# A change to a kernel

A Trainium2 kernel in raw Bass. Each change is traced through the code before it is run; then its result is given, and at the end why.

## The inputs

The reference program's inputs, by name, type and shape:

~~~text
L0_attn_query: float32 [1, 4096, 256]
L0_attn_Wq: float32 [256, 256]
L0_attn_bq: float32 [256]
L0_attn_Wk: float32 [256, 256]
L0_attn_bk: float32 [256]
L0_attn_Wv: float32 [256, 256]
L0_attn_bv: float32 [256]
L0_attn_Wo: float32 [256, 256]
L0_attn_bo: float32 [256]
L0_attn_gq: float32 [256]
L0_attn_betaq: float32 [256]
L0_attn_gk: float32 [256]
L0_attn_betak: float32 [256]
L0_attn_gv: float32 [256]
L0_attn_betav: float32 [256]
L0_attn_go: float32 [256]
L0_attn_betao: float32 [256]
L0_attn_scale: float32 []
L0_ffn_scale: float32 [256]
L0_ffn_centroids: float32 [8, 256]
L0_ffn_up_w: float32 [8, 256, 1024]
L0_ffn_down_w: float32 [8, 512, 256]
~~~

## The kernel

This version passes the check below. Parts that the changes do not touch are left out, as marked.

~~~python
from contextlib import ExitStack
import concourse.bass as bass
from concourse import mybir
ALU = mybir.AluOpType
ACT = mybir.ActivationFunctionType
AX = mybir.AxisListType
F32 = mybir.dt.float32
F32R = mybir.dt.float32r
BF16 = mybir.dt.bfloat16
I32 = mybir.dt.int32
U16 = mybir.dt.uint16
P = 128
N = 4096
D = 256
DC = D // P
NT = N // P
E = 8
HID = 512
HC = HID // P
ST = NT + E - 1
PAD = 16
CH = 4
CT = CH * P
NCH = NT // CH
YW = 3 * D + E
ROWA = 2 * D + 1
LN_EPS = 1e-5
RMS_EPS = 1e-6
G_, B_, BETA_, FS_, SCALE_ = 0, 8, 16, 24, 26
NV = 27
C_NEAR, C_TRI, C_PICK, C_SCAN, C_HEAD, C_SUM, C_END = 0, 384, 640, 896, 1024, 1152, 1280
SPLITS = {4: [(0, 0), (0, 1), (1, 0)], 5: [(1, 1), (5, 0)], 6: [(6, 0), (7, 0), (2, 0)],
          7: [(2, 1), (3, 0), (3, 1)], 8: [(4, 0), (4, 1), (5, 1)], 9: [(6, 1), (7, 1)]}
SPLIT_ORDER = [unit for c in sorted(SPLITS) for unit in SPLITS[c]]
def build(nc, x, wq, wk, wv, wo, vectors, centroids, up_w, down_w, consts, blocks, eye, out):
    with ExitStack() as ctx:
        sem = lambda name: ctx.enter_context(nc.semaphore(name))
        block_arena = [(nc.sbuf_base + 63) // 64 * 64]
        def place(name, shape, dt, at=None):
            size = 4 if dt in (F32, F32R, I32) else 2
            for n in shape[1:]:
                size *= n
            size = (size + 31) // 32 * 32
            if at is None:
                at = block_arena[0]
                block_arena[0] += size
            return nc.alloc_sbuf_tensor_at(name, shape, dt, offset=at), at
# ... lines 48 to 53 left out
        w_raw, _ = place("w_raw", [P, 4, DC, D], F32, at=at_down)
        w_cen, _ = place("w_cen", [P, DC, YW + D], F32, at=at_down + 12288)
        sgn_row, _ = place("sgn_row", [P, 4, D], F32, at=at_down + 26880)
        up_hi, at_hi = place("up_hi", [P, E, DC, 2 * HID], F32R)
# ... lines 58 to 71 left out
        b_row, _ = place("b_row", [P, 4 * D], BF16)
        b_pick, _ = place("b_pick", [P, P], BF16)
        at_xh = [at_hi, at_hi + 1024]
        at_xl = [at_hi + 2048, at_hi + 3072]
        x_hi = [place(f"x_hi{k}", [P, DC, P], F32R, at=at_xh[k])[0] for k in range(2)]
        x_lo = [place(f"x_lo{k}", [P, DC, P], F32R, at=at_xl[k])[0] for k in range(2)]
# ... lines 78 to 84 left out
        xn, at_xn = zip(*[place(f"xn{k}", [P, D + 2], F32) for k in range(4)])
        ident, _ = place("ident", [P, P], F32)
# ... lines 87 to 107 left out
        dots, _ = place("dots", [P, NT, E + 1], F32, at=at_hi + 6912)
# ... lines 109 to 134 left out
        thr2, _ = place("thr2", [P, 2], F32)
        row_a = [place(f"row_a{k}", [P, ROWA], F32, at=at_xn[2 * k] if k < 2 else None)[0] for k in range(4)]
        row_s = [place(f"row_s{k}", [P, D], BF16)[0] for k in range(4)]
        over = [at_w]
        def over_weights(name, n, shape, dt=F32):
            made = []
            for k in range(n):
                made.append(place(f"{name}{k}", shape, dt, at=over[0])[0])
                over[0] += 4 * shape[1] * (shape[2] if len(shape) > 2 else 1)
            return made
        e_xh, e_xl = over_weights("e_xh", 2, [P, DC, P], F32R), over_weights("e_xl", 2, [P, DC, P], F32R)
        e_hh = over_weights("e_hh", 2, [P, HC, P], F32R)
        e_o = over_weights("e_o", 4, [P, D])
        e_hl = over_weights("e_hl", 2, [P, HC, P], F32R)
        e_h, e_z = over_weights("e_h", 2, [P, HID]), over_weights("e_z", 2, [P, D])
        (d_hi,), (d_lo,) = over_weights("d_hi", 1, [P, HC, D], F32R), over_weights("d_lo", 1, [P, HC, D], F32R)
        assert over[0] <= at_w_end, (over[0], at_w_end)
        assert block_arena[0] <= nc.sbuf_usable_end, (block_arena[0], nc.sbuf_usable_end)
        bank = [ctx.enter_context(nc.psum_tensor(f"bank{k}", [P, 512], F32)) for k in range(8)]
        rows_a = nc.dram_tensor("rows_a", (N, ROWA), F32, kind="Internal").ap()
        rows_s = nc.dram_tensor("rows_s", (N, D), BF16, kind="Internal").ap()
        slots = nc.dram_tensor("slots", (ST * P, 1), I32, kind="Internal").ap()
        near = cst[:, C_NEAR:C_TRI]
        tri = cst[:, C_TRI:C_PICK].rearrange("p (a b) -> p a b", a=2)
        pick = cst[:, C_PICK:C_SCAN]
        scan_tri = cst[:, C_SCAN:C_HEAD]
        head = cst[:, C_HEAD:C_SUM]
        sum_rows = cst[:, C_SUM:C_END]
        ld_w = [sem(f"ld_w{p}") for p in range(4)]
        ld_c, ld_t, ld_b, x_loaded = sem("ld_c"), sem("ld_t"), sem("ld_b"), sem("x_loaded")
        x_copied, up_loaded, down_loaded = sem("x_copied"), sem("up_loaded"), sem("down_loaded")
        consts_set = sem("consts_set")
# ... lines 167 to 174 left out
        out_n, neg_made, rows_clear = sem("out_n"), sem("neg_made"), sem("rows_clear")
        stats_done, rstd_done, xn_done, rms_put = sem("stats_done"), sem("rstd_done"), sem("xn_done"), sem("rms_put")
        xt_done, hi_done, lo_done = sem("xt_done"), sem("hi_done"), sem("lo_done")
        row_put = [sem(f"row_put{k}") for k in range(4)]
        qk_done, v_done, squared, rs_done = sem("qk_done"), sem("v_done"), sem("squared"), sem("rs_done")
        spiked, dots_done, var_n, st_n = sem("spiked"), sem("dots_done"), sem("var_n"), sem("st_n")
        inv_n, nx_done, table_read = sem("inv_n"), sem("nx_done"), sem("table_read")
        sums_done, qt_done, qt_kept = sem("sums_done"), sem("qt_done"), sem("qt_kept")
        hot_done, ranks_done, pos_done, none_put, id_put, ids_back = (
            sem("hot_done"), sem("ranks_done"), sem("pos_done"), sem("none_put"), sem("id_put"), sem("ids_back"))
# ... lines 185 to 194 left out
        eht_done, eht_kept, down_done, z_done, g_done, sg_done, o_done = (
            sem("eht_done"), sem("eht_kept"), sem("down_done"), sem("z_done"), sem("g_done"), sem("sg_done"), sem("o_done"))
        def after(eng, s, count):
            if not isinstance(count, int) or count > 0:
                eng.wait_ge(s, count)
        def tile_of(buffer, t):
            return buffer[:, bass.ds(t, 1), :].rearrange("p a n -> p (a n)")
        def chain(eng, s):
            count = [0]
            def step(ins):
                count[0] += 1
                ins.then_inc(s, 1)
                eng.wait_ge(s, count[0])
            return step
        block = ctx.enter_context(nc.Block())
        @block.sync
        def _(sp):
            for p, w in enumerate((wq, wk, wv, wo)):
                sp.dma_start(w_raw[:, p, :, :], w.rearrange("(c p) n -> p c n", p=P)).then_inc(ld_w[p], 16)
            for g in range(NT // 4):
                if g:
                    sp.wait_ge(x_loaded, 16 * g)
                sp.dma_start(xs[:, 4 * g:4 * g + 4, :],
                             x[512 * g:512 * g + 512, :].rearrange("(t p) n -> p t n", p=P)).then_inc(x_loaded, 16)
            sp.wait_ge(none_made, 1)
            sp.dma_start(slots.rearrange("(s p) a -> s (p a)", p=P), none[:, :]).then_inc(none_put, 16)
            sp.wait_ge(setup_done, 1)
            sp.wait_ge(b_kept, 1)
            for t in range(NT):
                sp.wait_ge(rms_put, t + 1)
                sp.dma_start(rows_a[t * P:(t + 1) * P, 0:D + 1], xn[t % 4][:, 0:D + 1]).then_inc(row_put[t % 4], 16)
                if t == NT // 2:
                    sp.dma_start(blk_tab[:, :].bitcast(U16), blocks).then_inc(ld_b, 16)
# ... lines 228 to 249 left out
        def _(pe):
# ... lines 251 to 259 left out
            for p in range(4):
                pe.wait_ge(ld_w[p], 16)
                for ic in range(DC):
                    for oc in range(DC):
                        last = pe.transpose(bank[p][:, ic * D + oc * P:ic * D + (oc + 1) * P],
                                            w_raw[:, p, oc, ic * P:(ic + 1) * P], ident[:, :])
                last.then_inc(w_turned, 1)
            def rows_from(cols, where):
                for n in range(8):
                    last = pe.matmul(bank[where + n // 4][:, n % 4 * P:(n % 4 + 1) * P],
                                     cols[:, n:n + 1].broadcast_to([P, P]), ident[:, :], start=True, stop=True)
                last.then_inc(rows_made, 1)
            pe.wait_ge(cols_made, 1)
# ... lines 273 to 276 left out
            for c in range(DC):
                pe.matmul(bank[7][:, c * P:(c + 1) * P], vc[:, FS_ + c:FS_ + c + 1].broadcast_to([P, P]),
                          ident[:, :], start=True, stop=True)
            for c in range(DC):
                last = pe.matmul(bank[7][:, D:D + E], ones32[:, :], small[:, 64 + E * c:64 + E * c + E],
# ... lines 282 to 286 left out
            for n in range(8):
                for part in range(3):
                    last = pe.matmul(bank[4 + n // 4][32 * part:32 * part + 32, n % 4 * P:(n % 4 + 1) * P],
                                     b16[:, 8 * part + n:8 * part + n + 1].broadcast_to([P, 32]), ident16[:, :],
                                     start=True, stop=True)
            last.then_inc(rows_made, 1)
            pe.wait_ge(w_centred, 1)
            pe.wait_ge(ny_kept, 2)
            pe.wait_ge(ld_t, 16)
            def transpose_x(k, i):
                t, s = k + 4 * i, k % 2
                pe.wait_ge(xn_done, t + 1)
                for c in range(DC):
                    last = pe.transpose(bank[s][:, c * P:(c + 1) * P], xn[k % 4][:, c * P:(c + 1) * P], ident[:, :])
                last.then_inc(xt_done, 1)
            def project(k, i):
                t, s = k + 4 * i, k % 2
                if k == 0:
                    pe.wait_ge(setup_done, 1)
                    pe.wait_ge(b_kept, 1)
                pe.wait_ge(lo_done, t + 1)
                for b, c0, c1, done in ((2 + s, 0, 2 * D, qk_done), (4 + s, 2 * D, YW, v_done)):
                    if done is qk_done:
                        after(pe, spiked, 3 * (t - 1) - 1)
                    else:
                        after(pe, dots_done, t - 1)
                    first = True
                    for left, right in ((x_hi, w_hi), (x_hi, w_lo), (x_lo, w_hi)):
                        for c in range(DC):
                            pe.matmul(bank[b][:, 0:c1 - c0], left[s][:, c, :], right[:, c, c0:c1],
                                      start=first, stop=False)
                            first = False
                    cb = min(c1, 3 * D)
                    pe.matmul(bank[b][:, 0:cb - c0], b_pick[0:96, :], b_row[0:96, c0:cb],
                              start=False, stop=True).then_inc(done, 1)
            def accumulate(k, i):
                t = k + 4 * i
                pe.wait_ge(spiked, 3 * (t + 1))
                after(pe, qt_kept, t)
                for c in range(DC):
                    last = pe.transpose(bank[7][:, 64 * c:64 * c + 64].bitcast(BF16),
                                        tile_of(q_sp, t)[:, c * P:(c + 1) * P], ident16[:, :])
                last.then_inc(qt_done, 1)
                for c in range(DC):
                    pe.matmul(bank[6][:, c * P:(c + 1) * P], tile_of(k_sp, t)[:, c * P:(c + 1) * P],
                              tile_of(v_sp, t + PAD)[:, c * P:(c + 1) * P], start=False, stop=False,
                              skip_group_check=True)
                pe.matmul(bank[6][:, D:2 * D], pick[:, bass.ds(4 * t, P)], tile_of(v_sp, t + PAD),
                          start=False, stop=False, skip_group_check=True).then_inc(sums_done, 1)
            def step_a(k, i):
                if k < NT:
                    transpose_x(k, i)
                if 0 <= k - 1 < NT:
                    project(k - 1, i)
                if 0 <= k - 3 < NT:
                    accumulate(k - 3, i)
            for k in range(4):
                step_a(k, 0)
            with pe.Fori(0, NT // 4 - 1) as i:
                for k in range(4, 8):
                    step_a(k, i)
            for k in range(NT, NT + 3):
                step_a(k, 0)
            pe.wait_ge(pads_cleared, 1)
            def attend_near(k, i, h):
                c, ps, hs = k + 2 * i, bank[h], slice(h * P, (h + 1) * P)
                after(pe, at_spiked, DC * (c - 1) + h + 1)
                for b in range(CH):
                    for n, d in enumerate((2, 4, 8, 16)):
                        for side in range(2):
                            at = PAD + b + (d if side else -d)
                            pe.matmul(ps[:, b * P:(b + 1) * P], tile_of(v_sp, CH * c + at)[:, hs],
                                      tri[:, side, :], start=(b == 0 and n == 0 and side == 0), stop=False)
                for j in range(-1, CH + 1):
                    a, b = max(0, j - 1), min(CH, j + 2)
                    pe.matmul(ps[:, a * P:b * P], tile_of(v_sp, CH * c + (PAD + j))[:, hs],
                              near[:, (a - j + 1) * P:(b - j + 1) * P], start=False, stop=False)
            def attend_sums(k, i, h):
                c, ps, hs = k + 2 * i, bank[h], slice(h * P, (h + 1) * P)
                pe.matmul(ps[:, :], sc16[:, hs], blk_tab[:, bass.ds(c * CT, CT)], start=False, stop=False)
                for part in (m_hi, m_lo):
                    last = pe.matmul(ps[:, :], part[:, hs], q_t[:, h, bass.ds(c * CT, CT)], start=False,
                                     stop=(part is m_lo))
                last.then_inc(at_done, 1)
            def attend(k, i):
                for h in range(DC):
                    attend_near(k, i, h)
                    attend_sums(k, i, h)
            def project_out(k, i):
                c, s = k + 2 * i, k % 2
                pe.wait_ge(at_spiked, DC * (c + 1))
                for pair in range(2):
                    ps = bank[2 + 2 * s + pair]
                    after(pe, s_made, CH * (c - 2) + 2 * pair + 2)
                    for n in range(2):
                        tl = 2 * pair + n
                        o = ps[:, n * D:(n + 1) * D]
                        for m, w in enumerate((wo_hi, wo_lo)):
# ... lines 385 to 389 left out
            pe.wait_ge(m_done, 1)
            pe.wait_ge(qt_kept, NT)
            pe.matmul(bank[7][:, 0:D], sum_rows, sc16[:, :], start=True, stop=True).then_inc(sv_done, 1)
            for h in range(DC):
# ... lines 394 to 417 left out
            def turn_rows(k, i):
                s = k + 4 * i
                pe.wait_ge(got_a[k % 4], 16 * (k // 4 + i + 1))
                after(pe, ext_kept, s)
                for c in range(DC):
                    last = pe.transpose(bank[7][:, c * P:(c + 1) * P], row_a[k % 4][:, c * P:(c + 1) * P], ident[:, :])
                last.then_inc(ext_done, 1)
            def turn_hidden(k, i):
                s = k + 4 * i
                if k == 0:
                    pe.wait_ge(s_made, NT)
                pe.wait_ge(act_done, s + 1)
                after(pe, eht_kept, s)
                for c in range(HC):
                    last = pe.transpose(bank[5][:, c * P:(c + 1) * P], e_h[k % 2][:, c * P:(c + 1) * P], ident[:, :])
                last.then_inc(eht_done, 1)
# ... lines 434 to 450 left out
            def expert_down(k, i):
                s = k + 4 * i
                after(pe, z_done, s - 1)
                for n, (left, w) in enumerate(((e_hh, d_hi), (e_hl, d_hi), (e_hh, d_lo))):
                    if n == 0:
                        pe.wait_ge(d_high, s + 1)
                        pe.wait_ge(hid_high, s + 1)
                    else:
                        pe.wait_ge((eht_kept, d_low)[n - 1], s + 1)
                    for c in range(HC):
                        last = pe.matmul(bank[k % 2][:, 0:D], left[k % 2][:, c, :], w[:, c, :],
                                         start=(n == 0 and c == 0), stop=(n == 2 and c == HC - 1))
                last.then_inc(down_done, 1)
            def step_c(k, i):
                if k < ST:
                    e = pe.value_load(expert[0:1, bass.ds(k + 4 * i, 1)], min_val=0, max_val=E - 1)
                    turn_rows(k, i)
                if 0 <= k - 2 < ST:
                    expert_down(k - 2, i)
                if 0 <= k - 1 < ST:
                    turn_hidden(k - 1, i)
                if k < ST:
                    expert_up(k, i, e)
            pe.wait_ge(pos_done, 2)
            for k in range(4):
                step_c(k, 0)
            with pe.Fori(0, (ST - 4) // 4) as i:
                for k in range(4, 8):
                    step_c(k, i)
            for k in range(ST // 4 * 4, ST + 2):
                step_c(k, 0)
        @block.scalar
        def _(act):
            act.dma_start(ident[:, :], eye).then_inc(ld_c, 16)
            act.dma_start(vec_raw[:, :], vectors).then_inc(ld_c, 16)
            act.dma_start(cen_raw[:, :], centroids).then_inc(ld_c, 16)
            act.dma_start(cst[:, :].bitcast(U16), consts).then_inc(ld_t, 16)
            act.wait_ge(consts_set, 5)
            act.activation(junk[0][:, 0:1], ones16[:, 0:1], ACT.Silu).then_inc(table_read, 1)
            def normalize(k, i):
                t = k + 4 * i
                act.wait_ge(rstd_done, k // 2 + 2 * i + 1)
                act.wait_ge(x_loaded, 16 * (k // 4 + i + 1))
                if k >= 4:
                    act.wait_ge(xt_done, t - 3)
                    act.wait_ge(sq_done, t - 3)
                    act.wait_ge(row_put[k % 4], 16 * (k // 4 + i))
                act.activation(xn[k % 4][:, 0:D], tile_of(xs, t), ACT.Identity, bias=nmr[:, bass.ds(t, 1)],
                               scale=inv_std[:, bass.ds(t, 1), 0:1].rearrange("p a b -> p (a b)")).then_inc(xn_done, 1)
            act.wait_ge(rows_made, 1)
            for h in range(2):
                last = act.activation(sgn_row[:, 2 * h:2 * h + 2, :].rearrange("p a n -> p (a n)"), bank[6 + h][:, :],
                                      ACT.Copy)
            last.then_inc(sgn_kept, 1)
            act.wait_ge(rows_made, 2)
            for h in range(2):
                last = act.activation(thr[:, 512 * h:512 * h + 512], bank[4 + h][:, :], ACT.Copy)
            last.then_inc(thr_kept, 1)
            normalize(0, 0)
            act.wait_ge(w_centred, 1)
            act.activation(w_hi[:, :, :], w_cen[:, :, 0:YW], ACT.Copy).then_inc(w_high, 1)
            act.activation(wo_hi[:, :, :], w_cen[:, :, YW:YW + D], ACT.Copy).then_inc(w_high, 1)
            act.wait_ge(rows_made, 3)
            for h in range(2):
                last = act.activation(b_row[0:96, 512 * h:512 * h + 512], bank[4 + h][0:96, :], ACT.Copy)
            last.then_inc(b_kept, 1)
            def step_a(k, i):
                t, s = k + 4 * i, k % 2
                if k < NT:
                    act.wait_ge(xt_done, t + 1)
                    act.activation(x_hi[s][:, :, :], bank[s][:, 0:D].rearrange("p (c n) -> p c n", c=DC),
                                   ACT.Copy).then_inc(hi_done, 1)
                if k + 1 < NT:
                    normalize(k + 1, i)
                if k >= 1:
                    u, su = t - 1, (k - 1) % 2
                    act.wait_ge(qk_done, u + 1)
                    if k == 1:
                        act.wait_ge(table_read, 1)
                    for n in range(3):
                        if n == 2:
                            act.wait_ge(v_done, u + 1)
                        after(act, squared, 3 * (u - 1) + n + 1)
                        src = bank[2 + su][:, n * D:(n + 1) * D] if n < 2 else bank[4 + su][:, 0:D]
                        act.activation(junk[n][:, :], src, ACT.Square,
                                       accum_out=tile_of(ss, u)[:, n:n + 1]).then_inc(squared, 1)
                    act.wait_ge(sq_done, u + 1)
                    after(act, nx_done, u)
                    act.activation(junk[3][:, :], sq[su][:, :], ACT.Square,
                                   accum_out=tile_of(dots, u)[:, E:E + 1]).then_inc(nx_done, 1)
            for k in range(4):
                step_a(k, 0)
            with act.Fori(0, NT // 4 - 2) as i:
                for k in range(4, 8):
                    step_a(k, i)
            for k in range(NT - 4, NT + 1):
                step_a(k, 0)
            def squares_out(k, i):
                c, s = k + 2 * i, k % 2
                for pair in range(2):
                    act.wait_ge(wo_done, 2 * c + pair + 1)
                    for n in range(2):
                        m = 2 * pair + n
                        after(act, wo_sq, CH * (c - 1) + m + 1)
                        act.activation(junk[m][:, :], bank[2 + 2 * s + pair][:, n * D:(n + 1) * D], ACT.Square,
                                       accum_out=ss_out(c, m)).then_inc(wo_sq, 1)
            def ss_out(c, n):
                return ss[:, bass.ds(c * CH + n, 1), 3:4].rearrange("p a b -> p (a b)")
            def high_parts(c):
                for e, half in SPLITS[c]:
                    act.activation(up_hi[:, e, half, :], up_raw[:, e, half, :], ACT.Copy,
                                   scale=vc[:, FS_ + half:FS_ + half + 1]).then_inc(up_high, 1)
# ... lines 563 to 576 left out
            def turned_high(k, i):
                s = k + 4 * i
                act.wait_ge(ext_done, s + 1)
                after(act, up_done, 2 * (s - 1))
                act.activation(e_xh[k % 2][:, :, :], bank[7][:, 0:D].rearrange("p (c n) -> p c n", c=DC),
                               ACT.Copy).then_inc(ext_high, 1)
            turned_high(0, 0)
            high_parts(NCH + 1)
            def step_c(k, i):
# ... lines 586 to 601 left out
                if k < ST:
                    act.wait_ge(up_done, 2 * s + 1)
                    after(act, eht_done, s - 1)
                    act.activation(e_h[b][:, :], bank[3][:, :], ACT.Silu,
                                   scale=row_a[k % 4][:, D:D + 1]).then_inc(gate_done, 1)
            act.wait_ge(down_loaded, 16 * E)
            for k in range(4):
                step_c(k, 0)
            with act.Fori(0, (ST - 4) // 4) as i:
                for k in range(4, 8):
                    step_c(k, i)
# ... lines 613 to 615 left out
        def _(dve):
            V = nc.vector
            step = chain(dve, dve_n)
            for m, val in ((ones32, 1.0), (ones16, 1.0), (mean_w, 1.0 / D), (zeros16, 0.0)):
                V.memset(m[:, :], val).then_inc(consts_set, 1)
            step(V.memset(b_pick[:, :], 0.0))
            for part in range(3):
                last = V.memset(b_pick[32 * part:32 * part + 1, :], 1.0)
            last.then_inc(consts_set, 1)
            def stats(k, i, part):
                t = k + 4 * i
                m, v, into = mv2[:, k % 4, 0:1], mv2[:, k % 4, 1:2], tile_of(var_in, t)
                if part == 0:
                    dve.wait_ge(x_loaded, 16 * (k // 4 + i + 1))
                    V.bn_stats(st6[:, k % 4, :], tile_of(xs, t)).then_inc(st_n, 1)
                if part == 1:
                    dve.wait_ge(st_n, t + 1)
                    dve.sem_inc(dve_passed, 1)
                    V.bn_aggr(mv2[:, k % 4, :], st6[:, k % 4, :]).then_inc(aggr_done, 1)
                if part == 2:
                    dve.wait_ge(aggr_done, t + 1)
                    V.tensor_scalar(into[:, 0:1], v, LN_EPS, None, ALU.add).then_inc(var_n, 1)
                    V.tensor_scalar(neg_mean[:, bass.ds(t, 1)], m, -1.0, None, ALU.mult)
                if part == 3:
                    dve.wait_ge(var_n, t + 1)
                    V.reciprocal(inv_var[:, bass.ds(t, 1)], into[:, 0:1]).then_inc(inv_n, 1)
                if part == 4:
                    dve.wait_ge(inv_n, t + 1)
                    V.tensor_scalar(into[:, 1:2], v, inv_var[:, bass.ds(t, 1)], RMS_EPS, ALU.mult,
                                    ALU.add).then_inc(stats_done, 1)
            def low_part(k, i):
                t, s = k + 4 * i, k % 2
                dve.wait_ge(hi_done, t + 1)
                V.tensor_tensor(x_lo[s][:, :, :], bank[s][:, 0:D].rearrange("p (c n) -> p c n", c=DC),
                                x_hi[s][:, :, :].bitcast(F32), ALU.subtract).then_inc(lo_done, 1)
            dve.wait_ge(vec_turned, 1)
            step(V.tensor_copy(small[:, 48:64], bank[4][:, 64:80]))
            V.tensor_copy(vc[:, :], bank[4][:, 0:NV]).then_inc(vec_kept, 1)
            dve.wait_ge(vec_kept, 1)
            gain, beta = vc[:, G_:G_ + 8], vc[:, BETA_:BETA_ + 8]
            mag, inv, dead = (small[:, 8 * n:8 * n + 8] for n in (1, 2, 4))
            step(V.tensor_scalar(sgn, gain, 0.0, 2.0, ALU.is_ge, ALU.mult))
            step(V.tensor_tensor(small[:, 64:80], small[:, 48:64], small[:, 48:64], ALU.mult))
            V.tensor_scalar(sgn, sgn, -1.0, None, ALU.add).then_inc(cols_made, 1)
            for c in range(DC):
                V.tensor_scalar(w_cen[:, c, 3 * D:YW], small[:, 48 + E * c:56 + E * c],
                                vc[:, FS_ + c:FS_ + c + 1], None, ALU.mult)
            dve.wait_ge(cols_made, 1)
# ... lines 664 to 678 left out
            step(V.tensor_scalar(small[:, 96:104], small[:, 96:104], 1.0 / D, None, ALU.mult))
            for part in range(5):
                for k in range(4):
                    stats(k, 0, part)
            dve.wait_ge(sgn_kept, 1)
            for p in range(4):
                at = p * D if p < 3 else YW
                for c in range(DC):
                    last = V.scalar_tensor_tensor(w_cen[:, c, at:at + D], bank[p][:, c * D:(c + 1) * D],
# ... lines 688 to 695 left out
            step(V.tensor_tensor(bc, bc, sgn, ALU.mult))
            step(V.tensor_copy(ident16[:, :], ident[:, :]))
            for part in range(3):
                last = V.tensor_copy(b16[:, 8 * part:8 * part + 8], bc)
                if part < 2:
                    step(last)
                    step(V.tensor_tensor(bc, bc, b16[:, 8 * part:8 * part + 8], ALU.subtract))
            last.then_inc(cols_made, 1)
            dve.wait_ge(cen_summed, 1)
            V.tensor_copy(fs_row[:, :], bank[7][:, 0:D]).then_inc(ny_kept, 1)
            V.tensor_copy(ny[:, :], bank[7][:, D:D + E]).then_inc(ny_kept, 1)
            dve.wait_ge(w_high, 2)
            V.tensor_tensor(w_lo[:, :, :], w_cen[:, :, 0:YW], w_hi[:, :, :].bitcast(F32), ALU.subtract)
            V.tensor_tensor(wo_lo[:, :, :], w_cen[:, :, YW:YW + D], wo_hi[:, :, :].bitcast(F32),
                            ALU.subtract).then_inc(setup_done, 1)
            low_part(0, 0)
            for part in range(5):
                for k in range(4, 8):
                    stats(k, 0, part)
            dve.wait_ge(thr_kept, 1)
            def spikes(k, i, n):
                t, s = k + 4 * i, k % 2
                r = tile_of(rs, t)
                source = bank[2 + s][:, n * D:(n + 1) * D] if n < 2 else bank[4 + s][:, 0:D]
                V.scalar_tensor_tensor(tile_of((q_sp, k_sp, v_sp)[n], t + (PAD if n == 2 else 0)), source,
                                       r[:, n:n + 1], thr[:, n * D:(n + 1) * D], ALU.mult, ALU.is_ge).then_inc(spiked, 1)
            def keep_dots(k, i):
                V.tensor_copy(tile_of(dots, k + 4 * i)[:, 0:E], bank[4 + k % 2][:, D:D + E]).then_inc(dots_done, 1)
            def keep_qt(k, i):
                t = k + 4 * i
                dve.wait_ge(qt_done, t + 1)
                V.tensor_copy(q_t[:, :, bass.ds(t * P, P)],
                              bank[7][:, 0:P].bitcast(BF16).rearrange("p (c n) -> p c n", c=DC)).then_inc(qt_kept, 1)
            def step_a(k, i, ahead):
                if 0 < k < NT:
                    low_part(k, i)
                if ahead:
                    stats(k + 8, i, 0)
                if ahead:
                    stats(k + 8, i, 1)
                if 0 <= k - 2 < NT:
                    dve.wait_ge(rs_done, k - 1 + 4 * i)
                for n in range(3):
                    if 0 <= k - 2 < NT:
                        spikes(k - 2, i, n)
                    if ahead:
                        stats(k + 8, i, n + 2)
                if 0 <= k - 2 < NT:
                    keep_dots(k - 2, i)
                if 0 <= k - 3 < NT:
                    keep_qt(k - 3, i)
            for k in range(4):
                step_a(k, 0, True)
            with dve.Fori(0, NT // 4 - 3) as i:
                for k in range(4, 8):
                    step_a(k, i, True)
            for k in range(NT - 8, NT + 3):
                step_a(k, 0, False)
            dve.wait_ge(sums_done, NT)
            V.tensor_copy(sc16[:, :], bank[6][:, D:2 * D]).then_inc(m_done, 1)
            dve.wait_ge(sv_done, 1)
            dve.wait_ge(nx_done, NT)
            step(V.tensor_copy(sv_row[:, :], bank[7][:, 0:D]))
            step(V.scalar_tensor_tensor(m_f[:, :], bank[6][:, 0:D], 2.0, sv_row[:, :], ALU.mult, ALU.subtract))
            step(V.tensor_tensor(m_f[:, :].rearrange("p (c n) -> p c n", c=DC),
                                 m_f[:, :].rearrange("p (c n) -> p c n", c=DC),
                                 head.unsqueeze(1).broadcast_to([P, DC, P]), ALU.mult))
            step(V.tensor_copy(m_hi[:, :], m_f[:, :]))
            V.tensor_tensor(m_lo[:, :], m_f[:, :], m_hi[:, :], ALU.subtract).then_inc(m_done, 1)
            over_e = lambda m: m.unsqueeze(2).broadcast_to([P, NT, E])
            over_t = lambda m: m.unsqueeze(1).broadcast_to([P, NT, E])
            A, B, HOT = ra[:, :, :], rb[:, :, :], hot[:, :, :]
            nx, rms = (m.rearrange("p t a -> p (t a)") for m in (dots[:, :, E:E + 1], inv_std[:, :, 1:2]))
            dve.wait_ge(dots_done, NT)
            dve.wait_ge(nx_done, NT)
            dve.wait_ge(tables_made, 4)
            step(V.tensor_tensor(A, dots[:, :, 0:E], over_e(rms), ALU.mult))
            step(V.tensor_tensor(rt[:, 0, :], nx, rms, ALU.mult))
            step(V.tensor_tensor(rt[:, 0, :], rt[:, 0, :], rms, ALU.mult))
# ... lines 775 to 783 left out
            def attention_spikes(k, i):
                c, s = k + 2 * i, k % 2
                after(dve, wo_done, 2 * (c - 1))
                for h in range(DC):
                    dve.wait_ge(at_done, DC * c + h + 1)
                    V.tensor_scalar(a_sp[s][:, h, :], bank[h][:, :], scale, thr2[:, h:h + 1], ALU.mult,
                                    ALU.is_ge).then_inc(at_spiked, 1)
# ... lines 791 to 818 left out
            def output_spikes(k, i):
                c, s = k + 2 * i, k % 2
                if c >= 2:
                    dve.wait_ge(s_put[s], 16 * (c // 2))
                for pair in range(2):
                    dve.wait_ge(wo_rs, 2 * c + pair + 1)
                    for n in range(2):
                        tl = 2 * pair + n
                        V.scalar_tensor_tensor(s_out[s][:, tl, :], bank[2 + 2 * s + pair][:, n * D:(n + 1) * D],
                                               tile_of(rs, c * CH + tl)[:, 3:4], thr[:, 3 * D:4 * D],
                                               ALU.mult, ALU.is_ge).then_inc(s_made, 1)
            def low_parts(c):
                for e, half in SPLITS[c]:
                    dve.wait_ge(up_high, SPLIT_ORDER.index((e, half)) + 1)
                    last = V.scalar_tensor_tensor(up_lo[:, e, half, :], up_raw[:, e, half, :],
                                                  vc[:, FS_ + half:FS_ + half + 1],
                                                  up_hi[:, e, half, :].bitcast(F32), ALU.mult, ALU.subtract)
                    if half == 1:
                        last.then_inc(up_ready, 1)
# ... lines 838 to 845 left out
            def turned_low(k, i):
                s = k + 4 * i
                dve.wait_ge(ext_high, s + 1)
                after(dve, up_done, 2 * (s - 1))
                V.tensor_tensor(e_xl[k % 2][:, :, :], bank[7][:, 0:D].rearrange("p (c n) -> p c n", c=DC),
                                e_xh[k % 2][:, :, :].bitcast(F32), ALU.subtract).then_inc(ext_kept, 1)
# ... lines 852 to 893 left out
        def _(pool):
            G = nc.gpsimd
            step = chain(pool, pool_n)
            def held(s, count):
                after(pool, s, count)
                pool.sem_inc(pool_passed, 1)
# ... lines 900 to 913 left out
            G.tensor_scalar(neg16[:, :], sum_rows[:, 0:2], -16.0, None, ALU.mult).then_inc(neg_made, 1)
            def inverse_stds(pair):
                held(stats_done, 2 * (pair + 1))
                two = bass.ds(2 * pair, 2)
                G.tensor_tensor(inv_std[:, two, :], var_in[:, two, :], half_neg[:, :, :], ALU.pow).then_inc(group_n, 1)
                held(group_n, pair + 1)
                G.tensor_tensor(nmr[:, two], inv_std[:, two, 0:1].rearrange("p a b -> p (a b)"), neg_mean[:, two],
                                ALU.mult).then_inc(rstd_done, 1)
            def put_rms(k, i):
                t = k + 4 * i
                held(xn_done, t + 1)
                G.tensor_copy(xn[k % 4][:, D:D + 1],
                              inv_std[:, bass.ds(t, 1), 1:2].rearrange("p a b -> p (a b)")).then_inc(rms_put, 1)
            def norms(k, i):
                t, s = k + 4 * i, k % 2
                held(squared, 3 * (t + 1))
                held(rs_done, t - 1)
                G.tensor_tensor(pv[:, s, 0:3], tile_of(ss, t)[:, 0:3], eps3[:, :], ALU.add).then_inc(norm_n, 1)
                held(norm_n, t + 1)
                halves = half_neg[:, :, :].rearrange("p a b -> p (a b)")[:, 0:3]
                G.tensor_tensor(tile_of(rs, t)[:, 0:3], pv[:, s, 0:3], halves, ALU.pow).then_inc(rs_done, 1)
            def scaled(k, i):
                t = k + 4 * i
                held(nx_done, t - 1)
                G.tensor_tensor(sq[k % 2][:, :], xn[k % 4][:, 0:D], fs_row[:, :], ALU.mult).then_inc(sq_done, 1)
            def step_a(k, i, ahead):
                if k >= 1:
                    norms(k - 1, i)
                if k < NT:
                    put_rms(k, i)
                    scaled(k, i)
                if ahead and k % 2 == 1:
                    inverse_stds(k // 2 + 2 * i + 3)
            for pair in range(3):
                inverse_stds(pair)
            pool.wait_ge(ny_kept, 2)
            for k in range(4):
                step_a(k, 0, True)
            with pool.Fori(0, NT // 4 - 3) as i:
                for k in range(4, 8):
                    step_a(k, i, True)
            for k in range(NT - 8, NT + 1):
                step_a(k, 0, k < NT - 6)
            def number(c0, c1):
                for t in range(c0, c1):
                    G.indirect_dma_start(slots, bass.IndirectOffsetOnAxis(ap=pos[:, t:t + 1], axis=0),
                                         ids[:, t:t + 1], None, bounds_check=ST * P - 1,
                                         oob_is_err=False).then_inc(id_put, 16)
            def norms_out(k, i):
                c = k + 2 * i
                for pair in range(2):
                    of = lambda buffer: buffer[:, bass.ds(c * CH + 2 * pair, 2), 3:4].rearrange("p a b -> p (a b)")
                    held(wo_sq, CH * c + 2 * pair + 2)
                    held(wo_rs, 2 * c + pair - 1)
                    G.tensor_tensor(pv[:, pair, 0:2], of(ss), eps3[:, 0:2], ALU.add).then_inc(out_n, 1)
                    held(out_n, 2 * c + pair + 1)
                    G.tensor_tensor(of(rs), pv[:, pair, 0:2], half_neg[:, 0, :], ALU.pow).then_inc(wo_rs, 1)
            for k in range(4):
                pool.wait_ge(row_put[k], 16 * NT // 4)
            pool.wait_ge(xt_done, NT)
            for k in range(4):
# ... lines 975 to 977 left out
            def gather_a(k, i):
                s = k + 4 * i
                if k >= 4:
                    held(got_a[k % 4], 16 * (k // 4 + i))
                    held(got_s[k % 4], 16 * (k // 4 + i))
                G.tensor_copy(from_id[k % 4][:, :], slot_id[:, bass.ds(s, 1)]).then_inc(from_n, 1)
                held(from_n, s + 1)
                held(o_done, s - 3)
                G.indirect_dma_start(row_a[k % 4][:, :], None, rows_a,
                                     bass.IndirectOffsetOnAxis(ap=from_id[k % 4][:, :], axis=0),
                                     bounds_check=N - 1, oob_is_err=False).then_inc(got_a[k % 4], 16)
            def gather_s(k):
                G.indirect_dma_start(row_s[k % 4][:, :], None, rows_s,
                                     bass.IndirectOffsetOnAxis(ap=from_id[k % 4][:, :], axis=0),
                                     bounds_check=N - 1, oob_is_err=False).then_inc(got_s[k % 4], 16)
            def gather(k, i):
                gather_a(k, i)
                gather_s(k)
# ... lines 996 to 1014 left out
            def scatter(k, i):
                s = k + 4 * i
                if k >= 4:
                    held(sent[k % 4], 16 * (k // 4 + i))
                G.tensor_copy(to_id[k % 4][:, :], slot_id[:, bass.ds(s, 1)]).then_inc(to_n, 1)
                held(to_n, s + 1)
                held(o_done, s + 1)
                G.indirect_dma_start(out, bass.IndirectOffsetOnAxis(ap=to_id[k % 4][:, :], axis=0),
                                     e_o[k % 4][:, :], None, bounds_check=N - 1,
                                     oob_is_err=False).then_inc(sent[k % 4], 16)
# ... lines 1025 to 1038 left out
_NAMES = {"x": "L0_attn_query", "wq": "L0_attn_Wq", "wk": "L0_attn_Wk", "wv": "L0_attn_Wv", "wo": "L0_attn_Wo",
          "centroids": "L0_ffn_centroids", "up_w": "L0_ffn_up_w", "down_w": "L0_ffn_down_w"}
_VECTORS = ["L0_attn_gq", "L0_attn_gk", "L0_attn_gv", "L0_attn_go", "L0_attn_bq", "L0_attn_bk", "L0_attn_bv",
# ... lines 1042 to 1044 left out
    def bias(dist):
        n = dist + 1
        level = 12 - np.floor(np.log2(n)).astype(np.int64)
        return np.where(n >= N - 1, 0, level)
# ... lines 1049 to 1079 left out
    return bits(consts), bits(blocks.transpose(1, 0, 2, 3).reshape(P, N)), np.eye(P, dtype=np.float32)
def kernel(**inputs):
# ... lines 1082 to 1093 left out
    args = [nc.dram_tensor(f"in_{k}", arrays[k].shape, _mybir.dt.from_np(arrays[k].dtype), kind="ExternalInput").ap()
            for k in order]
    out = nc.dram_tensor("out_x", (N, D), F32, kind="ExternalOutput").ap()
# ... lines 1097 to 1100 left out
~~~

## The check

Each version is built for the chip and then run in the instruction-level simulator with its race detector on. The run must end, and the outputs must be finite and agree with the reference within bounds. A version can fail by a data race, a semaphore race, a deadlock, NaN or inf, wrong values, a read of memory that it has not written, or a refusal by the build. The simulator fills memory that was never written with NaN and refuses most reads of bytes that still belong to an earlier tile.

## Change 1, to the kernel above

~~~diff
--- before.py
+++ after.py
@@ -24,6 +24,7 @@
 NCH = NT // CH
 YW = 3 * D + E
 ROWA = 2 * D + 1
+RA = 12
 LN_EPS = 1e-5
 RMS_EPS = 1e-6
 G_, B_, BETA_, FS_, SCALE_ = 0, 8, 16, 24, 26
@@ -154,6 +155,7 @@
         rows_a = nc.dram_tensor("rows_a", (N, ROWA), F32, kind="Internal").ap()
         rows_s = nc.dram_tensor("rows_s", (N, D), BF16, kind="Internal").ap()
         slots = nc.dram_tensor("slots", (ST * P, 1), I32, kind="Internal").ap()
+        xt_bank, qk_bank, v_bank, qt_bank = bank[0], bank[1:4], bank[4:6], bank[7]
         near = cst[:, C_NEAR:C_TRI]
         tri = cst[:, C_TRI:C_PICK].rearrange("p (a b) -> p a b", a=2)
         pick = cst[:, C_PICK:C_SCAN]
@@ -294,37 +296,39 @@
             pe.wait_ge(ny_kept, 2)
             pe.wait_ge(ld_t, 16)
             def transpose_x(k, i):
-                t, s = k + 4 * i, k % 2
+                t, s = k + RA * i, k % 2
                 pe.wait_ge(xn_done, t + 1)
+                after(pe, lo_done, t)
                 for c in range(DC):
-                    last = pe.transpose(bank[s][:, c * P:(c + 1) * P], xn[k % 4][:, c * P:(c + 1) * P], ident[:, :])
+                    last = pe.transpose(xt_bank[:, c * P:(c + 1) * P], xn[k % 4][:, c * P:(c + 1) * P], ident[:, :])
                 last.then_inc(xt_done, 1)
             def project(k, i):
-                t, s = k + 4 * i, k % 2
+                t, s = k + RA * i, k % 2
                 if k == 0:
                     pe.wait_ge(setup_done, 1)
                     pe.wait_ge(b_kept, 1)
                 pe.wait_ge(lo_done, t + 1)
-                for b, c0, c1, done in ((2 + s, 0, 2 * D, qk_done), (4 + s, 2 * D, YW, v_done)):
+                for to, c0, c1, done in ((qk_bank[k % 3], 0, 2 * D, qk_done), (v_bank[s], 2 * D, YW, v_done)):
                     if done is qk_done:
-                        after(pe, spiked, 3 * (t - 1) - 1)
+                        if k >= 3:
+                            pe.wait_ge(spiked, 3 * (t - 2) - 1)
                     else:
                         after(pe, dots_done, t - 1)
                     first = True
                     for left, right in ((x_hi, w_hi), (x_hi, w_lo), (x_lo, w_hi)):
                         for c in range(DC):
-                            pe.matmul(bank[b][:, 0:c1 - c0], left[s][:, c, :], right[:, c, c0:c1],
+                            pe.matmul(to[:, 0:c1 - c0], left[s][:, c, :], right[:, c, c0:c1],
                                       start=first, stop=False)
                             first = False
                     cb = min(c1, 3 * D)
-                    pe.matmul(bank[b][:, 0:cb - c0], b_pick[0:96, :], b_row[0:96, c0:cb],
+                    pe.matmul(to[:, 0:cb - c0], b_pick[0:96, :], b_row[0:96, c0:cb],
                               start=False, stop=True).then_inc(done, 1)
             def accumulate(k, i):
-                t = k + 4 * i
+                t = k + RA * i
                 pe.wait_ge(spiked, 3 * (t + 1))
                 after(pe, qt_kept, t)
                 for c in range(DC):
-                    last = pe.transpose(bank[7][:, 64 * c:64 * c + 64].bitcast(BF16),
+                    last = pe.transpose(qt_bank[:, 64 * c:64 * c + 64].bitcast(BF16),
                                         tile_of(q_sp, t)[:, c * P:(c + 1) * P], ident16[:, :])
                 last.then_inc(qt_done, 1)
                 for c in range(DC):
@@ -342,10 +346,10 @@
                     accumulate(k - 3, i)
             for k in range(4):
                 step_a(k, 0)
-            with pe.Fori(0, NT // 4 - 1) as i:
-                for k in range(4, 8):
+            with pe.Fori(0, (NT - 8) // RA) as i:
+                for k in range(4, 4 + RA):
                     step_a(k, i)
-            for k in range(NT, NT + 3):
+            for k in range(NT - 4, NT + 3):
                 step_a(k, 0)
             pe.wait_ge(pads_cleared, 1)
             def attend_near(k, i, h):
@@ -488,13 +492,13 @@
             act.wait_ge(consts_set, 5)
             act.activation(junk[0][:, 0:1], ones16[:, 0:1], ACT.Silu).then_inc(table_read, 1)
             def normalize(k, i):
-                t = k + 4 * i
-                act.wait_ge(rstd_done, k // 2 + 2 * i + 1)
-                act.wait_ge(x_loaded, 16 * (k // 4 + i + 1))
+                t = k + RA * i
+                act.wait_ge(rstd_done, k // 2 + RA // 2 * i + 1)
+                act.wait_ge(x_loaded, 16 * (k // 4 + RA // 4 * i + 1))
                 if k >= 4:
                     act.wait_ge(xt_done, t - 3)
                     act.wait_ge(sq_done, t - 3)
-                    act.wait_ge(row_put[k % 4], 16 * (k // 4 + i))
+                    act.wait_ge(row_put[k % 4], 16 * (k // 4 + RA // 4 * i))
                 act.activation(xn[k % 4][:, 0:D], tile_of(xs, t), ACT.Identity, bias=nmr[:, bass.ds(t, 1)],
                                scale=inv_std[:, bass.ds(t, 1), 0:1].rearrange("p a b -> p (a b)")).then_inc(xn_done, 1)
             act.wait_ge(rows_made, 1)
@@ -515,10 +519,10 @@
                 last = act.activation(b_row[0:96, 512 * h:512 * h + 512], bank[4 + h][0:96, :], ACT.Copy)
             last.then_inc(b_kept, 1)
             def step_a(k, i):
-                t, s = k + 4 * i, k % 2
+                t, s = k + RA * i, k % 2
                 if k < NT:
                     act.wait_ge(xt_done, t + 1)
-                    act.activation(x_hi[s][:, :, :], bank[s][:, 0:D].rearrange("p (c n) -> p c n", c=DC),
+                    act.activation(x_hi[s][:, :, :], xt_bank[:, 0:D].rearrange("p (c n) -> p c n", c=DC),
                                    ACT.Copy).then_inc(hi_done, 1)
                 if k + 1 < NT:
                     normalize(k + 1, i)
@@ -531,7 +535,7 @@
                         if n == 2:
                             act.wait_ge(v_done, u + 1)
                         after(act, squared, 3 * (u - 1) + n + 1)
-                        src = bank[2 + su][:, n * D:(n + 1) * D] if n < 2 else bank[4 + su][:, 0:D]
+                        src = qk_bank[(k - 1) % 3][:, n * D:(n + 1) * D] if n < 2 else v_bank[su][:, 0:D]
                         act.activation(junk[n][:, :], src, ACT.Square,
                                        accum_out=tile_of(ss, u)[:, n:n + 1]).then_inc(squared, 1)
                     act.wait_ge(sq_done, u + 1)
@@ -540,8 +544,8 @@
                                    accum_out=tile_of(dots, u)[:, E:E + 1]).then_inc(nx_done, 1)
             for k in range(4):
                 step_a(k, 0)
-            with act.Fori(0, NT // 4 - 2) as i:
-                for k in range(4, 8):
+            with act.Fori(0, (NT - 8) // RA) as i:
+                for k in range(4, 4 + RA):
                     step_a(k, i)
             for k in range(NT - 4, NT + 1):
                 step_a(k, 0)
@@ -623,10 +627,10 @@
                 last = V.memset(b_pick[32 * part:32 * part + 1, :], 1.0)
             last.then_inc(consts_set, 1)
             def stats(k, i, part):
-                t = k + 4 * i
+                t = k + RA * i
                 m, v, into = mv2[:, k % 4, 0:1], mv2[:, k % 4, 1:2], tile_of(var_in, t)
                 if part == 0:
-                    dve.wait_ge(x_loaded, 16 * (k // 4 + i + 1))
+                    dve.wait_ge(x_loaded, 16 * (k // 4 + RA // 4 * i + 1))
                     V.bn_stats(st6[:, k % 4, :], tile_of(xs, t)).then_inc(st_n, 1)
                 if part == 1:
                     dve.wait_ge(st_n, t + 1)
@@ -644,9 +648,9 @@
                     V.tensor_scalar(into[:, 1:2], v, inv_var[:, bass.ds(t, 1)], RMS_EPS, ALU.mult,
                                     ALU.add).then_inc(stats_done, 1)
             def low_part(k, i):
-                t, s = k + 4 * i, k % 2
+                t, s = k + RA * i, k % 2
                 dve.wait_ge(hi_done, t + 1)
-                V.tensor_tensor(x_lo[s][:, :, :], bank[s][:, 0:D].rearrange("p (c n) -> p c n", c=DC),
+                V.tensor_tensor(x_lo[s][:, :, :], xt_bank[:, 0:D].rearrange("p (c n) -> p c n", c=DC),
                                 x_hi[s][:, :, :].bitcast(F32), ALU.subtract).then_inc(lo_done, 1)
             dve.wait_ge(vec_turned, 1)
             step(V.tensor_copy(small[:, 48:64], bank[4][:, 64:80]))
@@ -709,47 +713,44 @@
             V.tensor_tensor(wo_lo[:, :, :], w_cen[:, :, YW:YW + D], wo_hi[:, :, :].bitcast(F32),
                             ALU.subtract).then_inc(setup_done, 1)
             low_part(0, 0)
-            for part in range(5):
-                for k in range(4, 8):
-                    stats(k, 0, part)
             dve.wait_ge(thr_kept, 1)
             def spikes(k, i, n):
-                t, s = k + 4 * i, k % 2
+                t, s = k + RA * i, k % 2
                 r = tile_of(rs, t)
-                source = bank[2 + s][:, n * D:(n + 1) * D] if n < 2 else bank[4 + s][:, 0:D]
+                source = qk_bank[k % 3][:, n * D:(n + 1) * D] if n < 2 else v_bank[s][:, 0:D]
                 V.scalar_tensor_tensor(tile_of((q_sp, k_sp, v_sp)[n], t + (PAD if n == 2 else 0)), source,
                                        r[:, n:n + 1], thr[:, n * D:(n + 1) * D], ALU.mult, ALU.is_ge).then_inc(spiked, 1)
             def keep_dots(k, i):
-                V.tensor_copy(tile_of(dots, k + 4 * i)[:, 0:E], bank[4 + k % 2][:, D:D + E]).then_inc(dots_done, 1)
+                V.tensor_copy(tile_of(dots, k + RA * i)[:, 0:E], v_bank[k % 2][:, D:D + E]).then_inc(dots_done, 1)
             def keep_qt(k, i):
-                t = k + 4 * i
+                t = k + RA * i
                 dve.wait_ge(qt_done, t + 1)
                 V.tensor_copy(q_t[:, :, bass.ds(t * P, P)],
-                              bank[7][:, 0:P].bitcast(BF16).rearrange("p (c n) -> p c n", c=DC)).then_inc(qt_kept, 1)
+                              qt_bank[:, 0:P].bitcast(BF16).rearrange("p (c n) -> p c n", c=DC)).then_inc(qt_kept, 1)
             def step_a(k, i, ahead):
                 if 0 < k < NT:
                     low_part(k, i)
                 if ahead:
-                    stats(k + 8, i, 0)
+                    stats(k + 4, i, 0)
                 if ahead:
-                    stats(k + 8, i, 1)
+                    stats(k + 4, i, 1)
                 if 0 <= k - 2 < NT:
-                    dve.wait_ge(rs_done, k - 1 + 4 * i)
+                    dve.wait_ge(rs_done, k - 1 + RA * i)
                 for n in range(3):
                     if 0 <= k - 2 < NT:
                         spikes(k - 2, i, n)
                     if ahead:
-                        stats(k + 8, i, n + 2)
+                        stats(k + 4, i, n + 2)
                 if 0 <= k - 2 < NT:
                     keep_dots(k - 2, i)
                 if 0 <= k - 3 < NT:
                     keep_qt(k - 3, i)
             for k in range(4):
                 step_a(k, 0, True)
-            with dve.Fori(0, NT // 4 - 3) as i:
-                for k in range(4, 8):
+            with dve.Fori(0, (NT - 8) // RA) as i:
+                for k in range(4, 4 + RA):
                     step_a(k, i, True)
-            for k in range(NT - 8, NT + 3):
+            for k in range(NT - 4, NT + 3):
                 step_a(k, 0, False)
             dve.wait_ge(sums_done, NT)
             V.tensor_copy(sc16[:, :], bank[6][:, D:2 * D]).then_inc(m_done, 1)
@@ -943,8 +944,8 @@
                     put_rms(k, i)
                     scaled(k, i)
                 if ahead and k % 2 == 1:
-                    inverse_stds(k // 2 + 2 * i + 3)
-            for pair in range(3):
+                    inverse_stds(k // 2 + 2 * i + 2)
+            for pair in range(2):
                 inverse_stds(pair)
             pool.wait_ge(ny_kept, 2)
             for k in range(4):
@@ -953,7 +954,7 @@
                 for k in range(4, 8):
                     step_a(k, i, True)
             for k in range(NT - 8, NT + 1):
-                step_a(k, 0, k < NT - 6)
+                step_a(k, 0, k < NT - 4)
             def number(c0, c1):
                 for t in range(c0, c1):
                     G.indirect_dma_start(slots, bass.IndirectOffsetOnAxis(ap=pos[:, t:t + 1], axis=0),
~~~

### Trace

1. The diff, hunk by hunk.
- Constant `RA = 12`.
- Names: `xt_bank`=bank 0, `qk_bank`=banks 1 to 3, `v_bank`=banks 4 and 5, `qt_bank`=bank 7.
- PE: `transpose_x` uses bank 0 only and adds `after(pe, lo_done, t)`. `project` rotates q/k over three banks, with its `spiked` wait one tile looser. `accumulate` only renames. The Fori covers 12 tiles per trip and the tail starts at NT-4.
- ACT: `normalize` counts are rescaled, `x_hi` reads bank 0, the squares read the rotated bank, and the loop is 12-wide.
- DVE: `stats` and `low_part` are rescaled and the second stats block (tiles 4 to 7) goes. `spikes`, `keep_dots` and `keep_qt` move to the new banks. Stats lead by 4 instead of 8.
- Pool: `inverse_stds` leads by one pair less, the initial pairs are 2, and the tail condition is `k < NT - 4`.

2. Trip counts. `(NT - 8) // RA` is 24 // 12 = 2. The old PE loop, `Fori(0, 7)` over four steps followed by a tail from 32, shows that the bound is exclusive. The new PE loop does steps 4..15 and 16..27, then `range(28, 35)`. ACT does 4..27, then 28..32. DVE does 4..27, then 28..34. No step is lost or repeated. Since 12 is a multiple of 2, 3 and 4, `k % 2`, `k % 3` and `k % 4` equal the same residues of t on every trip.

3. Rescaled counts. `normalize(16, 1)` is t=28: `rstd_done` 8+6+1=15 covers pairs 0..14, and pair 14 is tiles 28 and 29. `x_loaded` is 16*(4+3+1)=128, the eighth group, tiles 28..31. `row_put[0]` is 16*7, meaning tiles 0,4,..,24 stored, and tile 24 was the last holder of xn[0]. For `normalize(5, 0)`, `row_put[1]` is 16, tile 1. All agree.

4. Can bank 0 be overwritten while it is still read? `transpose_x(t)` waits `lo_done` >= t, so `low_part(t-1)` has finished. That instruction waited for `hi_done` >= t, so ACT's read of tile t-1 is also finished. At t=0 the `after` emits nothing, but PE has waited `w_centred`, which follows the DVE reads of the turned weights. ACT's and DVE's reads of bank 0 are serialized by `hi_done`, so the pair of readers that the Trainium skill's PSUM page warns about does not overlap. Closed by `after(pe, lo_done, t)`.

5. With one transpose bank, are `x_hi[s]` and `x_lo[s]` still safe? ACT writes `x_hi` for t after `xt_done` t+1. That transpose is issued in PE step t, after `project(t-2)` in step t-1. The skill's TensorE page says matmuls start and complete in program order, so the earlier reads of this slot are done. `low_part(t)` follows through `hi_done`.

6. Is the looser q/k wait right? For t=3 the bank is `qk_bank[0]`, last held by tile 0. The wait is 3*(3-2)-1=2: q and k spikes of tile 0. For t=15 the count is 38 = 3*12+2, tile 12. For t=31 it is 86 = 3*28+2, tile 28. ACT's q/k squares precede these spikes through `squared`, `rs_done` and DVE's wait. Tiles 0 to 2 take no wait, because each meets a fresh bank; the setup contents of banks 1 to 3 were read before `w_centred`. Readers use `(k - 1) % 3` on ACT for u=k-1, and `k % 3` in `spikes` called with k-2: both are the tile's own residue.

7. Banks 4 and 5 keep `dots_done` >= t-1, covering tiles 0..t-2. `keep_dots(t-2)` comes after the v spikes of t-2 on DVE, which come after ACT's v square. Bank 5 at tile 1 was a setup bank, released by `b_kept` and `setup_done` at k == 0.

8. Handover to attention. `attend_near` for c=0 writes banks 0 and 1 with counts -1 and 0, so no wait on `at_spiked`. Bank 1 is now a q/k bank; tile 30 is its last user. Does anything order those reads? PE's last step runs `accumulate(31)`, which waits `spiked` 96, so all spikes are done, and they follow all q/k/v squares. Bank 0's last read, `low_part(31)`, was awaited by `project(31)` through `lo_done` 32. Banks 2 to 5 are written by `project_out` only after `at_spiked`, which follows `keep_dots(31)` in the DVE queue. Part of `project_out` is left out, but its waits on the first lines are printed.

9. Stats coverage. The initial block does tiles 0..3; steps 0..3 do 4..7; the loop does 8..19 and 20..31. The tail passes False. Each tile occurs once, in order, so counts such as `st_n` t+1 hold. `st6` and `mv2` still turn over four slots: slot k%4 is rewritten one step after its previous tile's part 4, in the same DVE queue, and every dependent read in the chain has its own wait.

10. Pool coverage. Pairs 0 and 1 come first; k=1 gives 2 and k=3 gives 3. The unchanged `Fori(0, 5)` gives 4+2i and 5+2i, pairs 4..13. The tail from 24 gives 14 at k=25 and 15 at k=27, with k < 28. Sixteen pairs, in order, matching `held(group_n, pair + 1)`.

11. Does the shorter lead deadlock? At odd k, Pool waits for tile k+4's stats, made in DVE step k. That step needs `hi_done` k+1 and `rs_done` k-1; the latter is Pool step k-1, already past. `hi_done` k+1 needs `normalize(k)`, whose pair k//2 came from Pool step at most k-3. At k=1, DVE has no `rs_done` wait. At k=27, tile 31 is finished in DVE step 27, needing `rs_done` 26 from Pool step 26.

12. The other ring: PE step k needs `lo_done` k from the start of DVE step k-1, spikes of tile k-4 from DVE step k-2, and dots through tile k-3 from DVE step k-1. `accumulate(k-3)` also needs DVE step k-1, including `keep_qt(k-4)`, fed by PE step k-1. DVE step k-1's norms need ACT's squares of tile k-3 from ACT step k-2, fed by PE step k-2. ACT step k-2 also needs `scaled(k-3)` from Pool step k-3, whose `held(nx_done, t - 1)` points to earlier ACT work. Every edge goes to an earlier step or earlier in the same step, so no cycle forms.

13. Removed block: its waits went with it, and the later stats occurrences carry the same waits. Dropping pair 2 before `ny_kept` adds no dependency, since DVE raises `ny_kept` without tiles 4 and up. Each `stats_done`, `lo_done` and `spiked` increment comes from DVE alone. No SBUF allocation grows, and every operand keeps its legal engine and shape.

14. No fault survives. The riskiest new access is attention's first write to bank 1, which now held q/k of tile 30; `pe.wait_ge(spiked, 3 * (t + 1))` in `accumulate(31)` closes it. The single transpose bank is closed by the `lo_done` wait. The forecast is that it passes, with small residual risk in the left-out lines.

Verdict before the run: it passes the check (chance of passing: 91 in 100).

### Result

The version passed the check. It also gave the right result on a Trainium2 chip.

## Why change 1 passed

A near version failed with a data race:

~~~text
PsumBankConflict: PSUM bank conflict (core 0): PE WRITE(bank0) and the earlier DVE READ(bank0) both use PSUM bank 0, partitions 0-31, and nothing orders them: the earlier instruction is DVE instruction #75 and engine PE is only synchronized with DVE instructions through #72.
Prior Instruction I-4346 : DVE TensorTensor wait:S[hi_done]>=1 out=[dt.float32r@x_lo0_75_set:[[256, 128], [1, 256]]] in=[dt.float32@bank0_set:[[512, 128], [1, 256]], dt.float32@x_hi0_73_set:[[256, 128], [1, 256]]] op=AluOpType.subtract  update:S[lo_done]++1
[cut]
~~~

From that version to this one (the hunks that bear on the fault; 10 others are left out):

~~~diff
--- before.py
+++ after.py
@@ -155,7 +156,5 @@
         rows_s = nc.dram_tensor("rows_s", (N, D), BF16, kind="Internal").ap()
         slots = nc.dram_tensor("slots", (ST * P, 1), I32, kind="Internal").ap()
-        xt_half = lambda s: bank[0][:, s * D:(s + 1) * D]
-        qk_bank, v_bank = [bank[1], bank[2], bank[3], bank[4]], [bank[5], bank[7]]
-        QT = 288
+        xt_bank, qk_bank, v_bank, qt_bank = bank[0], bank[1:4], bank[4:6], bank[7]
         near = cst[:, C_NEAR:C_TRI]
         tri = cst[:, C_TRI:C_PICK].rearrange("p (a b) -> p a b", a=2)
@@ -298,19 +297,20 @@
             pe.wait_ge(ld_t, 16)
             def transpose_x(k, i):
-                t, s = k + 4 * i, k % 2
+                t, s = k + RA * i, k % 2
                 pe.wait_ge(xn_done, t + 1)
+                after(pe, lo_done, t)
                 for c in range(DC):
-                    last = pe.transpose(xt_half(s)[:, c * P:(c + 1) * P], xn[k % 4][:, c * P:(c + 1) * P], ident[:, :])
+                    last = pe.transpose(xt_bank[:, c * P:(c + 1) * P], xn[k % 4][:, c * P:(c + 1) * P], ident[:, :])
                 last.then_inc(xt_done, 1)
             def project(k, i):
-                t, s = k + 4 * i, k % 2
+                t, s = k + RA * i, k % 2
                 if k == 0:
                     pe.wait_ge(setup_done, 1)
                     pe.wait_ge(b_kept, 1)
                 pe.wait_ge(lo_done, t + 1)
-                for to, c0, c1, done in ((qk_bank[k % 4], 0, 2 * D, qk_done), (v_bank[s], 2 * D, YW, v_done)):
+                for to, c0, c1, done in ((qk_bank[k % 3], 0, 2 * D, qk_done), (v_bank[s], 2 * D, YW, v_done)):
                     if done is qk_done:
-                        if k >= 4:
-                            pe.wait_ge(spiked, 3 * (t - 3) - 1)
+                        if k >= 3:
+                            pe.wait_ge(spiked, 3 * (t - 2) - 1)
                     else:
                         after(pe, dots_done, t - 1)
@@ -520,8 +520,8 @@
             last.then_inc(b_kept, 1)
             def step_a(k, i):
-                t, s = k + 4 * i, k % 2
+                t, s = k + RA * i, k % 2
                 if k < NT:
                     act.wait_ge(xt_done, t + 1)
-                    act.activation(x_hi[s][:, :, :], xt_half(s).rearrange("p (c n) -> p c n", c=DC),
+                    act.activation(x_hi[s][:, :, :], xt_bank[:, 0:D].rearrange("p (c n) -> p c n", c=DC),
                                    ACT.Copy).then_inc(hi_done, 1)
                 if k + 1 < NT:
@@ -649,7 +649,7 @@
                                     ALU.add).then_inc(stats_done, 1)
             def low_part(k, i):
-                t, s = k + 4 * i, k % 2
+                t, s = k + RA * i, k % 2
                 dve.wait_ge(hi_done, t + 1)
-                V.tensor_tensor(x_lo[s][:, :, :], xt_half(s).rearrange("p (c n) -> p c n", c=DC),
+                V.tensor_tensor(x_lo[s][:, :, :], xt_bank[:, 0:D].rearrange("p (c n) -> p c n", c=DC),
                                 x_hi[s][:, :, :].bitcast(F32), ALU.subtract).then_inc(lo_done, 1)
             dve.wait_ge(vec_turned, 1)
~~~

The change is most exposed at bank 0. Every tile's transpose now lands in `xt_bank`, and that bank is read twice per tile: by ACT for `x_hi`, then by DVE in `low_part`. `after(pe, lo_done, t)` in `transpose_x` holds tile t's write until `low_part(t-1)` has finished. That instruction waited on `hi_done`, so ACT's read of tile t-1 is finished too.

The near version also put transposes in bank 0, in alternating halves through `xt_half`, and `transpose_x` had no `lo_done` wait. Its message names a DVE subtract writing `x_lo0`, waiting `hi_done` >= 1, so it is `low_part` of tile 0. The PE instruction is not printed. It is likely tile 1's transpose, which PE issues before `project(0)` and its `lo_done` >= 1 wait. PE was synchronized with DVE only through #72, and the read was #75.

The deciding rule is in the message and in the Trainium skill's PSUM page: accesses by two engines conflict by bank and 32-partition quadrant, even at disjoint columns, so a half of a bank protects nothing. In the passing kernel before the change, `bank[s]` alternated banks 0 and 1, and `project(t-2)`'s `lo_done` wait came before tile t reused its bank.

The near version was not run on a chip here; the page measured such overlaps as hardware errors.

The trace in hindsight. Step 4 decided it: the `lo_done` wait covers both readers of the single bank. Step 9 is false where it says a slot "is rewritten one step after its previous tile's part 4". In the steady steps, `stats(k + 4, i, ...)` rewrites in step k the slot of tile k, whose part 4 ran in step k-4, four steps earlier. The waits in the chain still hold. Step 1 is wrong in two details that change nothing later: `accumulate` also has its tile index rescaled to `k + RA * i`, and `keep_dots` and `keep_qt` stay on banks 4, 5 and 7 under new names.

Step 4's start at tile 0 and step 6's first use of banks 1 to 3 rest on `w_centred`, whose increment is left out. Step 8's order for banks 2 to 5 is also given by the printed `dve.wait_ge(dots_done, NT)`. The simulator pass settles these handovers and the absence of a deadlock there, and the chip run gave the right result.

To carry over. When double-buffered transposes move into one PSUM bank, even into separate halves, check that the next PE write waits for the last reader of the previous tile, since conflicts go by bank and quadrant rather than by columns.
